# Reordered first-row weight splitting and Q/K projection schedule, with the high half of the layer norm moved to the scalar engine

A Trainium2 kernel in raw Bass, reviewed for correctness before it was run.

## The reference

~~~python
import numpy as np
import jax
import jax.numpy as jnp
def _softmax(x, axis=-1):
    return jax.nn.softmax(x, axis=axis)
def _gelu(x):
    return jax.nn.gelu(x, approximate=True)
def _silu(x):
    return jax.nn.silu(x)
def _sigmoid(x):
    return jax.nn.sigmoid(x)
def _layernorm(x, axis=-1, eps=1e-05):
    m = jnp.mean(x, axis=axis, keepdims=True)
    v = jnp.var(x, axis=axis, keepdims=True)
    return (x - m) / jnp.sqrt(v + eps)
def _scatter_add(tgt, idx, src, axis=0):
    return tgt.at[idx].add(src)
def _segment_sum(src, seg, n):
    return jax.ops.segment_sum(src, seg, n)
kernel_name = 'mk_prb_d1_jaxref_r4_b26716'
def setup_inputs(seed: int=0):
    np.random.seed(seed)
    _w = jnp.asarray
    def _L0_attn_setup():
        import jax, jax.numpy as jnp
        import numpy as np
        import math
        D_MODEL = 512
        NUM_HEADS = 16
        HEAD_DIM = D_MODEL // NUM_HEADS
        key = jax.random.key(seed)
        k_x, k_wqkv, k_bqkv, k_wo, k_bo = jax.random.split(key, 5)
        B, S = (2, 512)
        scale = 1.0 / math.sqrt(D_MODEL)
        return {'x': jax.random.normal(k_x, (B, S, D_MODEL), dtype=jnp.float32), 'w_qkv': jax.random.normal(k_wqkv, (3 * D_MODEL, D_MODEL), dtype=jnp.float32) * scale, 'b_qkv': jax.random.normal(k_bqkv, (3 * D_MODEL,), dtype=jnp.float32) * 0.01, 'w_out': jax.random.normal(k_wo, (D_MODEL, D_MODEL), dtype=jnp.float32) * scale, 'b_out': jax.random.normal(k_bo, (D_MODEL,), dtype=jnp.float32) * 0.01}
    _L0_attn_in = _L0_attn_setup()
    def _L0_ffn_setup():
        import jax, jax.numpy as jnp
        import numpy as np
        HIDDEN = 512
        INTER = 1408
        B, S = (2, 512)
        def _ternary(key, shape):
            return jax.random.randint(key, shape, -1, 2).astype(jnp.float32)
        key = jax.random.key(seed)
        ks = jax.random.split(key, 7)
        x = jax.random.normal(ks[0], (B, S, HIDDEN), dtype=jnp.float32)
        gate_w = _ternary(ks[1], (INTER, HIDDEN))
        up_w = _ternary(ks[2], (INTER, HIDDEN))
        down_w = _ternary(ks[3], (HIDDEN, INTER))
        gate_s = jax.random.uniform(ks[4], (INTER,), minval=0.01, maxval=0.1, dtype=jnp.float32)
        up_s = jax.random.uniform(ks[5], (INTER,), minval=0.01, maxval=0.1, dtype=jnp.float32)
        down_s = jax.random.uniform(ks[6], (HIDDEN,), minval=0.01, maxval=0.1, dtype=jnp.float32)
        return {'x': x, 'gate_w': gate_w, 'up_w': up_w, 'down_w': down_w, 'gate_s': gate_s, 'up_s': up_s, 'down_s': down_s}
    _L0_ffn_in = _L0_ffn_setup()
    _d = {'L0_attn_x': _L0_attn_in['x'], 'L0_attn_w_qkv': _L0_attn_in['w_qkv'], 'L0_attn_b_qkv': _L0_attn_in['b_qkv'], 'L0_attn_w_out': _L0_attn_in['w_out'], 'L0_attn_b_out': _L0_attn_in['b_out'], 'L0_ffn_gate_w': _L0_ffn_in['gate_w'], 'L0_ffn_up_w': _L0_ffn_in['up_w'], 'L0_ffn_down_w': _L0_ffn_in['down_w'], 'L0_ffn_gate_s': _L0_ffn_in['gate_s'], 'L0_ffn_up_s': _L0_ffn_in['up_s'], 'L0_ffn_down_s': _L0_ffn_in['down_s']}
    _x0 = _d['L0_attn_x']
    _d['L0_attn_x'] = jax.random.normal(jax.random.fold_in(jax.random.key(seed), 1), (16, 512, 512), dtype=_x0.dtype)
    del _x0
    return _d
def reference(L0_attn_x, L0_attn_w_qkv, L0_attn_b_qkv, L0_attn_w_out, L0_attn_b_out, L0_ffn_gate_w, L0_ffn_up_w, L0_ffn_down_w, L0_ffn_gate_s, L0_ffn_up_s, L0_ffn_down_s):
    def _L0_attn_ref(x, w_qkv, b_qkv, w_out, b_out):
        import jax, jax.numpy as jnp
        import numpy as np
        import math
        D_MODEL = 512
        NUM_HEADS = 16
        HEAD_DIM = D_MODEL // NUM_HEADS
        B, S, D = x.shape
        H, Hd = (NUM_HEADS, HEAD_DIM)
        qkv = jnp.einsum('bsd,ed->bse', x, w_qkv) + b_qkv
        qkv = qkv.reshape(B, S, 3, H, Hd)
        q = jnp.transpose(qkv[:, :, 0], (0, 2, 1, 3))
        k = jnp.transpose(qkv[:, :, 1], (0, 2, 1, 3))
        v = jnp.transpose(qkv[:, :, 2], (0, 2, 1, 3))
        scores = jnp.einsum('bhqd,bhkd->bhqk', q, k) / math.sqrt(Hd)
        causal = jnp.triu(jnp.full((S, S), -jnp.inf, dtype=scores.dtype), k=1)
        scores = scores + causal[None, None]
        attn = jax.nn.softmax(scores, axis=-1)
        out = jnp.einsum('bhqk,bhkd->bhqd', attn, v)
        out = jnp.transpose(out, (0, 2, 1, 3)).reshape(B, S, D)
        return jnp.einsum('bsd,ed->bse', out, w_out) + b_out
    def _L0_ffn_ref(x, gate_w, up_w, down_w, gate_s, up_s, down_s):
        import jax, jax.numpy as jnp
        import numpy as np
        HIDDEN = 512
        INTER = 1408
        B, S = (2, 512)
        def _ternary(key, shape):
            return jax.random.randint(key, shape, -1, 2).astype(jnp.float32)
        b, s, h = x.shape
        xf = x.reshape(b * s, h)
        g = jnp.einsum('th,ih->ti', xf, gate_w) * gate_s
        u = jnp.einsum('th,ih->ti', xf, up_w) * up_s
        hdn = jax.nn.silu(g) * u
        out = jnp.einsum('ti,hi->th', hdn, down_w) * down_s
        return out.reshape(b, s, -1)
    x = L0_attn_x
    xn = _layernorm(x, axis=-1)
    x = x + _L0_attn_ref(xn, L0_attn_w_qkv, L0_attn_b_qkv, L0_attn_w_out, L0_attn_b_out) + _L0_ffn_ref(xn, L0_ffn_gate_w, L0_ffn_up_w, L0_ffn_down_w, L0_ffn_gate_s, L0_ffn_up_s, L0_ffn_down_s)
    return x
_drawn_inputs = setup_inputs
def setup_inputs(seed=0):
    import zlib
    import numpy as np
    out = dict(_drawn_inputs(seed))
    spreads = {}
    factors = {'L0_attn_b_qkv': 8.0, 'L0_attn_b_out': 8.0}
    for name, (base, spread) in spreads.items():
        noise = np.random.default_rng([zlib.crc32(name.encode()), seed]).standard_normal(out[name].shape)
        drawn = base * np.exp(spread * noise) if base else spread * noise
        out[name] = jnp.asarray(drawn.astype(out[name].dtype))
    for name, factor in factors.items():
        out[name] = (out[name] * factor).astype(out[name].dtype)
    return out
~~~

## The kernel before

This version passed the check below.

Parts that the change does not touch are left out, as marked.

~~~python
from contextlib import ExitStack
import math
import concourse.bass as bass
from concourse import mybir
F32 = mybir.dt.float32
F16 = mybir.dt.float16
I32 = mybir.dt.int32
ALU = mybir.AluOpType
ACT = mybir.ActivationFunctionType
AX = mybir.AxisListType.X
ABSMAX = bass.bass_isa.ReduceOp.absmax
P = 128
B, S, D = 16, 512, 512
H, HD = 16, 32
FF = 1408
EPS = 1e-5
DC = D // P
TT = S // P
NT = FF // P
QK = 2 * D // P
E3 = 3 * D
HG = P // HD
KQ = 3 * HD
MROWS = 2
KS_ROWS = KQ + MROWS
MSCALE = 1024.0
BIGHALF = 32768.0
OW = 66
HSHIFT = 2.0 ** -7
PW = 1280
POFF = [0, 512, 1024, 896]
AOFF = [(4, 0), (2, 256), (4, 128), (3, 0)]
PARTS = dict(v=3, q=3, k=3, g=2, u=2)
QK_BEFORE = {0: 1, 2: 2, 4: 3}
ITEMS = [("v", 2), ("v", 3)]
for f in range(NT):
    if f in QK_BEFORE:
        ITEMS += [("q", QK_BEFORE[f]), ("k", QK_BEFORE[f])]
    ITEMS += [("g", f), ("u", f)]
STEPS = range(-1, H + 1)
PLACES = {-1: (3, 3, 2)} | {s: (2, 1, 1) for s in range(H - 1)}
def lay_out():
    parts = [(n, k) for n, (kind, _) in enumerate(ITEMS) for k in range(PARTS[kind])]
    placed, ends = {}, {}
    for step, counts in PLACES.items():
        for place, count in enumerate(counts):
            placed[step, place], parts = parts[:count], parts[count:]
            for n, k in placed[step, place]:
                if k == PARTS[ITEMS[n][0]] - 1:
                    ends.setdefault((step, place), []).append(n)
    assert not parts
    return placed, ends
PLACED, ENDS = lay_out()
def qk_count(kind, t):
    return 2 * t + (kind == "k") + 1
STACK_DMAS = 6
PER = dict(
# ... lines 58 to 63 left out
    ffn_scaled=TT, both_added=TT, out_added=TT,
    ln_stats=TT, ln_moments=TT, ln_vareps=1, ln_norm=TT, ln_hi=TT, ln_lo=TT, ln_rstd=1,
    masked=H, p_lo=H, ones_set=1, x_plus_bias=TT,
    stacked0=16 * STACK_DMAS * DC, stacked1=16 * STACK_DMAS * DC, stacked2=16 * STACK_DMAS * DC,
    stacked3=16 * STACK_DMAS * DC, x_loaded=16, res_loaded=16 * TT,
    out_stored=16 * TT,
)
LN_SEMS = {"ln_stats", "ln_moments", "ln_vareps", "ln_norm", "ln_hi", "ln_lo", "ln_rstd", "x_loaded",
           "x_turned", "x_t_done"}
QKV, GATE, UP, OUT, DOWN = range(5)
WIDTHS = [E3, FF, FF, D, D]
CHUNKS = [DC, DC, DC, DC, NT]
WB = 512
BLOCKS = [c * w // WB for c, w in zip(CHUNKS, WIDTHS)]
FIRST_BLOCK = [sum(BLOCKS[:i]) for i in range(5)]
GROUP, LAG = 2, 4
GROUPS = [[(FIRST_BLOCK[i] + j, min(GROUP, BLOCKS[i] - j)) for j in range(0, BLOCKS[i], GROUP)]
          for i in range(5)]
MAX_COL = {QKV: 0, "hidden": 1, GATE: 2, UP: 3, OUT: 4, DOWN: 5, "bias": 6}
# ... lines 83 to 86 left out
def block_program(nc, x, w_qkv_t, b_qkv, w_out_t, b_out, gate_t, up_t, down_t, gate_s, up_s, down_s, out):
    with ExitStack() as ctx:
        def sb(name, shape, dt=F32):
            return ctx.enter_context(nc.sbuf_tensor(name, shape, dt))
# ... lines 91 to 126 left out
        ps = ctx.enter_context(nc.psum_tensor("ps", [P, 8, 512], F32))
# ... lines 128 to 148 left out
        res = area(o_vv, 2 * TT * D).bitcast(F32).rearrange("p (t n) -> p t n", t=TT)
        x_in = area(o_p, 2 * TT * D).bitcast(F32).rearrange("p (t n) -> p t n", t=TT)
        x_hl = area(o_p + 2 * TT * D, 2 * TT * D).rearrange("p (w t n) -> p w t n", w=2, t=TT)
        def h_t(w, f, toks=slice(0, S)):
            return h_all[:, NT - 1 - f, w, toks]
# ... lines 154 to 164 left out
        sem = {n: ctx.enter_context(nc.semaphore(n)) for n in PER}
        weights_loaded = [ctx.enter_context(nc.semaphore(f"weights_loaded{i}")) for i in range(5)]
        smalls_loaded = ctx.enter_context(nc.semaphore("smalls_loaded"))
        part_max_found = [ctx.enter_context(nc.semaphore(f"part_max_found{i}")) for i in range(5)]
        max_found = ctx.enter_context(nc.semaphore("max_found"))
        batch_ready = ctx.enter_context(nc.semaphore("batch_ready"))
        max_reduced = ctx.enter_context(nc.semaphore("max_reduced"))
        scaling = ctx.enter_context(nc.semaphore("scaling"))
        qkv_scaled = ctx.enter_context(nc.semaphore("qkv_scaled"))
        ffn_in_scaled = ctx.enter_context(nc.semaphore("ffn_in_scaled"))
        outs_scaled = ctx.enter_context(nc.semaphore("outs_scaled"))
        w_hi_done = ctx.enter_context(nc.semaphore("w_hi_done"))
        w_lo_done = ctx.enter_context(nc.semaphore("w_lo_done"))
        lo_found = ctx.enter_context(nc.semaphore("lo_found"))
        flags_done = ctx.enter_context(nc.semaphore("flags_done"))
        consts_done = ctx.enter_context(nc.semaphore("consts_done"))
        wait_over = {e: ctx.enter_context(nc.semaphore(f"wait_over_{e}")) for e in ("dve", "pool", "sp")}
        block = ctx.enter_context(nc.Block())
        N_CONSTS = 8
        N_QKV_SCALED = 7
        N_FFN_IN_SCALED = 4
        SPLIT_AT_START = {-1: (GATE, range(0, 4)), 0: (UP, range(0, 3))}
        SPLIT_AT_END = {-1: (GATE, range(4, 6)), 0: (UP, range(3, 6)), 5: (OUT, range(0, 1)), 6: (OUT, range(1, 2))}
        SPLIT_AT_END |= {s: (DOWN, range(s - 7, s - 6)) for s in range(7, 11)} | {11: (DOWN, range(4, 6))}
        FFN_FLAG_STEP = 1
        OUT_MAX_STEP = 2
        DOWN_MAX_STEPS = [3, 4, 5]
        OUTS_SPLIT = {4: (OUT, range(2)), 5: (DOWN, range(0, 2)), 6: (DOWN, range(2, 4)), 7: (DOWN, range(4, 6))}
        @block.sync
        def _(sp):
            sp.dma_start(x_in, x[0].rearrange("(t p) n -> p t n", p=P)).then_inc(sem["x_loaded"], 16)
            def load(i):
                sp.dma_start(float32_of(FIRST_BLOCK[i], BLOCKS[i]).rearrange("p (c n) -> p c n", c=CHUNKS[i]),
                             sources[i].rearrange("(c p) n -> p c n", p=P)).then_inc(weights_loaded[i], 16)
            for dst, src in [
                (bqk[:, :], b_qkv[0:2 * D].rearrange("(t p) -> p t", p=P)),
                (bv_bc[:, :], b_qkv[2 * D:E3].partition_broadcast(P)),
                (gs[:, :], gate_s.rearrange("(t p) -> p t", p=P)),
                (us[:, :], up_s.rearrange("(t p) -> p t", p=P)),
                (bout_bc[:, :], b_out.partition_broadcast(P)),
                (downs_bc[:, :], down_s.partition_broadcast(P)),
            ]:
                sp.dma_start(dst, src, allow_slow_non_contiguous=True).then_inc(smalls_loaded, 16)
            for i in (QKV, GATE, UP, OUT, DOWN):
                load(i)
            def row(b, last):
                for t in range(DC):
                    for j in range(HG):
                        name = f"stacked{j}"
                        if t:
                            sp.wait_ge(sem[name], at(b, name, 16 * STACK_DMAS * t)).then_inc(wait_over["sp"], 1)
                        for side, dst in enumerate([qs, ks]):
                            if j == 0:
# ... lines 218 to 225 left out
                if not last:
                    sp.dma_start(x_in, x[b + 1].rearrange("(t p) n -> p t n", p=P)).then_inc(sem["x_loaded"], 16)
                for t in range(TT):
                    sp.dma_start(res[:, t, :], x[b].rearrange("(t p) n -> p t n", p=P)[:, t, :])\
# ... lines 230 to 240 left out
        def _(pe):
            def mm(o, l, r, start, stop):
                return nc.tensor.matmul(o, lhsT=l, rhs=r, start=start, stop=stop, skip_group_check=True)
            def turn_x(b):
                pe.wait_ge(sem["ln_lo"], at(b, "ln_lo", TT))
                if not (isinstance(b, int) and b == 0):
                    pe.wait_ge(sem["attn_t_done"], at(b - 1, "attn_t_done", DC))
# ... lines 248 to 258 left out
            def ffn_weights_ready():
                pe.wait_ge(w_lo_done, groups_until(UP))
                pe.wait_ge(flags_done, 1)
                has_lo["gate, up"] = pe.value_load(lo_flag[0:1, 0:1].bitcast(I32))
            def out_weights_ready():
                pe.wait_ge(w_lo_done, groups_until(DOWN))
                pe.wait_ge(flags_done, 2)
                has_lo["down"] = pe.value_load(lo_flag[0:1, 1:2].bitcast(I32))
            def row(b, first, last_row):
# ... lines 268 to 332 left out
                def scores_for_max(s, val):
                    name = f"stacked{s % HG}"
                    pe.wait_ge(sem[name], at(b, name, 16 * STACK_DMAS * (s // HG + 1)))
                    if s == 0:
                        if not first:
# ... lines 338 to 416 left out
                def project(t):
# ... lines 418 to 421 left out
                    for k, (a, v) in enumerate([(0, 0), (1, 0), (0, 1)]):
                        for c in range(DC):
                            last = mm(ps[:, t, :], o_t[:, c, v, toks], weight(OUT, a, c, slice(0, D)),
                                      k == 0 and c == 0, k == 2 and c == DC - 1)
                    last.then_inc(sem["proj_ready"], 1)
                values(H - 2)
# ... lines 428 to 435 left out
                project(0)
                project(1)
                if not last_row:
                    turn_x(b + 1)
                project(2)
                project(3)
            row(0, True, False)
            with pe.Fori(1, B - 1) as b:
                row(b, False, False)
            row(B - 1, False, True)
        @block.scalar
        def _(act):
            def split_hi(i, groups):
                for n in groups:
                    done = groups_until(i - 1) + n
                    if done >= 2:
                        act.wait_ge(w_lo_done, done - 1)
                    block, count = GROUPS[i][n]
                    nc.scalar.activation(part_of(0, block, count),
                                         float32_of(block, count).rearrange("p (j n) -> p j n", n=WB), ACT.Copy,
                                         scale=inv[:, MAX_COL[i]:MAX_COL[i] + 1]).then_inc(w_hi_done, 1)
            act.wait_ge(qkv_scaled, 1)
            split_hi(QKV, range(len(GROUPS[QKV])))
            def keep_x(b, first):
                if not first:
                    act.wait_ge(sem["up_ready"], at(b - 1, "up_ready", NT))
                for c in range(DC):
                    act.wait_ge(sem["x_turned"], at(b, "x_turned", c + 1))
                    nc.scalar.copy(x_t[:, c, :, :].rearrange("p w n -> p (w n)"),
                                   ps[:, 4 + c, :].bitcast(F16)).then_inc(sem["x_t_done"], 1)
            keep_x(0, True)
            act.wait_ge(qkv_scaled, N_QKV_SCALED)
            def row(b, first, last_row):
                def qk_hi(bank, kind, t):
                    n = qk_count(kind, t)
                    act.wait_ge(sem["qk_ready"], at(b, "qk_ready", n))
                    tile = t + (DC if kind == "k" else 0)
                    nc.scalar.activation(stage[:, t % 2, int(kind == "k"), 0, :], ps[:, bank, :], ACT.Identity,
                                         bias=bqk[:, tile:tile + 1]).then_inc(sem["qk_hi"], 1)
                def v_hi(t):
                    act.wait_ge(sem["v_biased"], at(b, "v_biased", t + 1))
                    if t == 0 and not (isinstance(b, int) and b == 0):
                        act.wait_ge(sem["out_stored"], at(b - 1, "out_stored", 16 * TT))
                    nc.scalar.copy(vv[:, t, :, 0:HD], hidden_tmp[:, t % 2, :].rearrange("p (h d) -> p h d", h=H))\
                        .then_inc(sem["v_hi"], 1)
                def tanh(bank, f):
                    act.wait_ge(sem["gate_ready"], at(b, "gate_ready", f + 1))
                    if f < 2:
                        act.wait_ge(sem["v_lo"], at(b, "v_lo", TT - 1 + f))
                    else:
                        act.wait_ge(sem["h_lo"], at(b, "h_lo", f - 1))
                    nc.scalar.activation(hidden_tmp[:, f % 2, :], ps[:, bank, :], ACT.Tanh,
                                         scale=tanh_scale[:, f:f + 1]).then_inc(sem["tanh_done"], 1)
                def h_hi(f):
                    act.wait_ge(sem["hidden"], at(b, "hidden", f + 1))
                    nc.scalar.copy(h_t(0, f), hidden_tmp[:, f % 2, :]).then_inc(sem["h_hi"], 1)
                def first_read(step, place):
                    for n in ENDS.get((step, place), []):
                        kind, i = ITEMS[n]
                        if kind in "qk":
                            qk_hi(6 + n % 2, kind, i)
                        elif kind == "g":
                            tanh(6 + n % 2, i)
                def second_read(step, place):
                    for n in ENDS.get((step, place), []):
                        kind, i = ITEMS[n]
                        if kind == "v":
                            v_hi(i)
# ... lines 504 to 509 left out
                for step in STEPS:
                    nxt, val = step + 1, step - 1
                    first_read(step - 1, 2)
                    if 0 <= step < H:
                        act.wait_ge(sem["masked"], at(b, "masked", step + 1))
                        if step >= 2:
                            act.wait_ge(sem["pv_ready"], at(b, "pv_ready", step - 1))
                        nc.scalar.copy(ph[step % 2], p32[step % 2]).then_inc(sem["p_hi"], 1)
                    if 0 <= val:
                        act.wait_ge(sem["pv_ready"], at(b, "pv_ready", val + 1))
                        if val:
                            act.wait_ge(sem["o_sum"], at(b, "o_sum", val))
                        nc.scalar.copy(o_lo_sb[:, :, :], ps[:, 5, 0:TT * OW].rearrange(
                            "p (t w) -> p t w", t=TT)[:, :, HD + 2:OW]).then_inc(sem["o_lo_part"], 1)
                    if first and step in SPLIT_AT_START:
                        act.wait_ge(ffn_in_scaled, N_FFN_IN_SCALED)
                        split_hi(*SPLIT_AT_START[step])
                    if nxt < H:
                        act.wait_ge(sem["max_rows_ready"], at(b, "max_rows_ready", nxt + 1))
                        nc.scalar.copy(qs[KQ:KS_ROWS, nxt, :], ps[0:MROWS, 3, :]).then_inc(sem["max_stored"], 1)
                    first_read(step, 0)
                    second_read(step - 1, 2)
                    second_read(step, 0)
                    first_read(step, 1)
                    if nxt < H:
                        act.wait_ge(sem["scores_ready"], at(b, "scores_ready", nxt + 1))
                        if nxt >= 2:
                            act.wait_ge(sem["p_lo"], at(b, "p_lo", nxt - 1))
                        nc.scalar.activation(p32[nxt % 2], ps_flat[:, 0:PW], ACT.Exp,
                                             scale=cst[:, 0:1]).then_inc(sem["exp_done"], 1)
                    second_read(step, 1)
                    if first and step in SPLIT_AT_END:
                        if SPLIT_AT_END[step][0] == OUT:
                            act.wait_ge(outs_scaled, 3)
                        split_hi(*SPLIT_AT_END[step])
                for c in range(DC):
                    act.wait_ge(sem["attn_turned"], at(b, "attn_turned", c + 1))
                    if c == 0:
                        act.wait_ge(sem["scores_ready"], at(b, "scores_ready", H))
                    nc.scalar.copy(o_t[:, c, :, :].rearrange("p w n -> p (w n)"),
                                   ps[:, 4 + c, :].bitcast(F16)).then_inc(sem["attn_t_done"], 1)
                if not last_row:
                    keep_x(b + 1, False)
            row(0, True, False)
            with act.Fori(1, B - 1) as b:
                row(b, False, False)
            row(B - 1, False, True)
        @block.vector
        def _(dve):
            v = nc.vector
            def reduce_max(i, part, parts):
                first, end = BLOCKS[i] * part // parts, BLOCKS[i] * (part + 1) // parts
                col = MAX_COL[i]
                dve.wait_ge(weights_loaded[i], 16)
                v.tensor_reduce(part_max[:, part:part + 1], float32_of(FIRST_BLOCK[i] + first, end - first), AX,
                                ALU.max, apply_absolute_value=True).then_inc(part_max_found[i], 1)
                if part == parts - 1:
                    dve.wait_ge(part_max_found[i], parts)
                    v.tensor_reduce(amax[:, col:col + 1], part_max[:, 0:parts], AX, ALU.max)\
                        .then_inc(max_found if i == QKV else batch_ready, 1)
                    dve.wait_ge(max_found if i == QKV else batch_ready, [5, 2, 3, 4, 5][i])
            def power_of_two(cols, count, done):
                v.tensor_scalar(amax_all[:, cols], amax_all[:, cols], 2.0 ** -60, None, ALU.max).then_inc(scaling, 1)
                dve.wait_ge(scaling, count + 1)
                v.tensor_scalar(two[:, cols].bitcast(I32), amax_all[:, cols].bitcast(I32), 0x7F800000, None,
# ... lines 575 to 577 left out
                dve.wait_ge(done, 3)
            def split_lo(i, groups):
                for n in groups:
                    dve.wait_ge(w_hi_done, groups_until(i - 1) + n + 1)
                    block, count = GROUPS[i][n]
                    v.scalar_tensor_tensor(out=part_of(1, block, count),
                                           in0=float32_of(block, count).rearrange("p (j n) -> p j n", n=WB),
                                           scalar=inv[:, MAX_COL[i]:MAX_COL[i] + 1], in1=part_of(0, block, count),
                                           op0=ALU.mult, op1=ALU.subtract).then_inc(w_lo_done, 1)
            def find_lo(col, first_block, n, count):
                v.tensor_reduce(lo_block[:, 0:n], part_of(1, first_block, n).bitcast(I32), AX, ALU.max,
                                apply_absolute_value=True).then_inc(lo_found, 1)
                dve.wait_ge(lo_found, count + 1)
                v.tensor_reduce(lo_max[:, col:col + 1], lo_block[:, 0:n], AX, ALU.max,
                                apply_absolute_value=True).then_inc(lo_found, 1)
            def prepare_qkv():
                dve.wait_ge(smalls_loaded, 16 * 6)
                hid, bias = MAX_COL["hidden"], MAX_COL["bias"]
                v.tensor_tensor(h_scale[:, :], gs[:, :], us[:, :], ALU.mult).then_inc(max_found, 1)
                v.tensor_reduce(amax[:, bias:bias + 1], bqk[:, :], AX, ALU.max, apply_absolute_value=True)\
                    .then_inc(max_found, 1)
# ... lines 599 to 603 left out
                reduce_max(QKV, 0, 1)
                v.tensor_tensor(amax[:, 0:1], amax[:, 0:1], amax[:, bias:bias + 1], ALU.max).then_inc(max_found, 1)
                dve.wait_ge(max_found, 6)
                v.tensor_tensor(amax[:, 0:1], amax[:, 0:1], amax[:, bias + 1:bias + 2], ALU.max)\
                    .then_inc(batch_ready, 1)
                dve.wait_ge(max_reduced, 1)
                power_of_two(slice(0, 2), 0, qkv_scaled)
                split_lo(QKV, range(len(GROUPS[QKV])))
                v.tensor_scalar(bqk[:, :], bqk[:, :], inv[:, 0:1], None, ALU.mult).then_inc(qkv_scaled, 1)
                v.tensor_scalar(bv_bc[:, :], bv_bc[:, :], inv[:, 0:1], None, ALU.mult).then_inc(qkv_scaled, 1)
                v.tensor_scalar(h_scale[:, :], h_scale[:, :], inv[:, hid:hid + 1], HSHIFT, ALU.mult, ALU.mult)\
                    .then_inc(qkv_scaled, 1)
                v.tensor_scalar(cst[:, 0:1], two[:, 0:1], two[:, 0:1], 1.0 / math.sqrt(HD), ALU.mult, ALU.mult)\
                    .then_inc(qkv_scaled, 1)
                dve.wait_ge(qkv_scaled, N_QKV_SCALED)
                reduce_max(GATE, 0, 1)
            def scale_ffn_in():
                dve.wait_ge(max_reduced, 2)
                power_of_two(slice(2, 4), 2, ffn_in_scaled)
                v.tensor_scalar(tanh_scale[:, :], gs[:, :], two[:, 2:3], 0.5, ALU.mult, ALU.mult)\
                    .then_inc(ffn_in_scaled, 1)
            def scale_outs():
                dve.wait_ge(max_reduced, 3)
                power_of_two(slice(4, 6), 4, outs_scaled)
                v.tensor_tensor(cst[:, 1:2], two[:, 0:1], two[:, 4:5], ALU.mult).then_inc(outs_scaled, 1)
                v.tensor_scalar(cst[:, 2:3], two[:, 1:2], two[:, 2:3], 0.5 / HSHIFT, ALU.mult, ALU.mult)\
                    .then_inc(outs_scaled, 1)
                dve.wait_ge(outs_scaled, 5)
                v.tensor_scalar(cst[:, 2:3], cst[:, 2:3], two[:, 3:4], two[:, 5:6], ALU.mult, ALU.mult)\
                    .then_inc(outs_scaled, 1)
                dve.wait_ge(outs_scaled, 6)
            def layernorm(b, first):
                dve.wait_ge(sem["x_loaded"], at(b, "x_loaded", 16))
                for t in range(TT):
                    v.bn_stats(stats[:, t, :], x_in[:, t, :]).then_inc(sem["ln_stats"], 1)
                for t in range(TT):
                    dve.wait_ge(sem["ln_stats"], at(b, "ln_stats", t + 1)).then_inc(wait_over["dve"], 1)
                    v.bn_aggr(moments[:, t, :], stats[:, t, :]).then_inc(sem["ln_moments"], 1)
                dve.wait_ge(sem["ln_moments"], at(b, "ln_moments", TT))
                v.tensor_scalar(vareps[:, :], moments[:, :, 1], EPS, None, ALU.add).then_inc(sem["ln_vareps"], 1)
            def normalise(b, t):
                dve.wait_ge(sem["ln_rstd"], at(b, "ln_rstd", 1))
                v.tensor_scalar(x_in[:, t, :], x_in[:, t, :], moments[:, t, 0:1], rstd[:, t:t + 1],
                                ALU.subtract, ALU.mult).then_inc(sem["ln_norm"], 1)
                dve.wait_ge(sem["ln_norm"], at(b, "ln_norm", t + 1))
                v.tensor_copy(x_hl[:, 0, t, :], x_in[:, t, :]).then_inc(sem["ln_hi"], 1)
                dve.wait_ge(sem["ln_hi"], at(b, "ln_hi", t + 1))
                v.tensor_tensor(x_hl[:, 1, t, :], x_in[:, t, :], x_hl[:, 0, t, :], ALU.subtract)\
                    .then_inc(sem["ln_lo"], 1)
            layernorm(0, True)
            for t in range(TT):
                normalise(0, t)
            prepare_qkv()
            def row(b, first, last_row):
                def qk_lo(bank, kind, t):
                    n = qk_count(kind, t)
                    dve.wait_ge(sem["qk_hi"], at(b, "qk_hi", n))
                    tile = t + (DC if kind == "k" else 0)
                    v.scalar_tensor_tensor(out=stage[:, t % 2, int(kind == "k"), 1, :], in0=ps[:, bank, :],
                                           scalar=bqk[:, tile:tile + 1],
                                           in1=stage[:, t % 2, int(kind == "k"), 0, :],
                                           op0=ALU.add, op1=ALU.subtract).then_inc(sem["qk_lo"], 1)
                def v_bias(bank, t):
                    dve.wait_ge(sem["v_ready"], at(b, "v_ready", t + 1))
# ... lines 668 to 671 left out
                def v_lo(t):
                    dve.wait_ge(sem["v_hi"], at(b, "v_hi", t + 1))
                    v.tensor_tensor(vv[:, t, :, HD + 2:OW],
                                    hidden_tmp[:, t % 2, :].rearrange("p (h d) -> p h d", h=H),
                                    vv[:, t, :, 0:HD], ALU.subtract).then_inc(sem["v_lo"], 1)
                def gated(bank, f):
                    dve.wait_ge(sem["tanh_done"], at(b, "tanh_done", f + 1))
                    v.scalar_tensor_tensor(out=hidden_tmp[:, f % 2, :], in0=hidden_tmp[:, f % 2, :], scalar=1.0,
                                           in1=ps[:, bank, :], op0=ALU.add, op1=ALU.mult).then_inc(sem["gated"], 1)
                def hidden(bank, f):
                    dve.wait_ge(sem["gated"], at(b, "gated", f + 1))
                    dve.wait_ge(sem["up_ready"], at(b, "up_ready", f + 1))
                    v.scalar_tensor_tensor(out=hidden_tmp[:, f % 2, :], in0=hidden_tmp[:, f % 2, :],
                                           scalar=h_scale[:, f:f + 1], in1=ps[:, bank, :], op0=ALU.mult,
                                           op1=ALU.mult).then_inc(sem["hidden"], 1)
                def h_lo(f):
                    dve.wait_ge(sem["h_hi"], at(b, "h_hi", f + 1))
                    v.tensor_tensor(h_t(1, f), hidden_tmp[:, f % 2, :], h_t(0, f), ALU.subtract)\
                        .then_inc(sem["h_lo"], 1)
                def first_read(step, place):
                    for n in ENDS.get((step, place), []):
                        kind, i = ITEMS[n]
                        bank = 6 + n % 2
                        if kind == "v":
# ... lines 696 to 709 left out
                def row_max(s):
                    for n, qts in enumerate([(3,), (0, 2), (1,)]):
                        dve.wait_ge(sem["max_scores_ready"], at(b, "max_scores_ready", 3 * s + n + 1))
                        for qt in qts:
                            bank, col = AOFF[qt]
                            v.tensor_reduce(minus_max[:, qt:qt + 1], ps[:, bank, col:col + (qt + 1) * P], AX,
                                            ALU.max, negate=True).then_inc(sem["block_max"], 1)
                    dve.wait_ge(sem["block_max"], at(b, "block_max", 4 * s + 4))
                    v.tensor_scalar(max_hl[:, :, 0], minus_max[:, :], 1.0 / MSCALE, None, ALU.mult)\
# ... lines 719 to 723 left out
                def attention_out(h):
# ... lines 725 to 736 left out
                    dve.wait_ge(sem["o_hi"], at(b, "o_hi", h + 1))
                    v.tensor_tensor(o_hl[:, 1, :, cols], o_tmp[:, :, :], o_hl[:, 0, :, cols], ALU.subtract)\
                        .then_inc(sem["o_lo"], 1)
                    dve.wait_ge(sem["o_lo"], at(b, "o_lo", h + 1))
                qk_lo(0, "q", 0)
                if first:
                    reduce_max(UP, 0, 3)
                qk_lo(1, "k", 0)
                if first:
                    reduce_max(UP, 1, 3)
                for t in range(2):
                    v_bias(4 + t, t)
                for t in range(2):
                    v_lo(t)
                if first:
                    reduce_max(UP, 2, 3)
                for step in STEPS[:-2]:
                    nxt, val = step + 1, step - 1
                    row_max(nxt)
                    if first and step in SPLIT_AT_START:
                        if step == -1:
                            scale_ffn_in()
                        split_lo(*SPLIT_AT_START[step])
                    if first and step == FFN_FLAG_STEP:
                        dve.wait_ge(w_lo_done, groups_until(UP))
                        find_lo(0, FIRST_BLOCK[GATE], BLOCKS[GATE] + BLOCKS[UP], 0)
                    first_read(step - 1, 2)
                    second_read(step - 1, 1)
                    if 0 <= val:
                        attention_out(val)
                    first_read(step, 0)
                    second_read(step - 1, 2)
                    first_read(step, 1)
                    second_read(step, 0)
                    if first and step == OUT_MAX_STEP:
                        reduce_max(OUT, 0, 1)
                    if first and step in DOWN_MAX_STEPS:
                        reduce_max(DOWN, DOWN_MAX_STEPS.index(step), len(DOWN_MAX_STEPS))
                    if first and step == DOWN_MAX_STEPS[-1]:
                        scale_outs()
                    if first and step in SPLIT_AT_END:
                        split_lo(*SPLIT_AT_END[step])
                    if first and step == max(SPLIT_AT_END):
                        dve.wait_ge(w_lo_done, groups_until(DOWN))
                        find_lo(1, FIRST_BLOCK[DOWN], BLOCKS[DOWN], 2)
                first_read(H - 2, 2)
                second_read(H - 2, 1)
                second_read(H - 2, 2)
                attention_out(H - 2)
                def combine(t):
                    dve.wait_ge(sem["proj_ready"], at(b, "proj_ready", t + 1))
                    v.scalar_tensor_tensor(out=ffn_out[:, t, :], in0=ps[:, t, :], scalar=cst[:, 1:2],
                                           in1=ffn_out[:, t, :], op0=ALU.mult, op1=ALU.add)\
                        .then_inc(sem["both_added"], 1)
                    dve.wait_ge(sem["both_added"], at(b, "both_added", t + 1))
                    dve.wait_ge(sem["x_plus_bias"], at(b, "x_plus_bias", t + 1))
                    v.tensor_tensor(res[:, t, :], res[:, t, :], ffn_out[:, t, :], ALU.add)\
                        .then_inc(sem["out_added"], 1)
                for t in range(TT):
                    if t == 3 and not last_row:
                        for i in range(TT):
                            normalise(b + 1, i)
                    dve.wait_ge(sem["down_ready"], at(b, "down_ready", t + 1))
                    if t == 0:
                        dve.wait_ge(sem["scores_ready"], at(b, "scores_ready", H))
                    v.scalar_tensor_tensor(out=ffn_out[:, t, :], in0=ps[:, t, :], scalar=cst[:, 2:3],
                                           in1=downs_bc[:, :], op0=ALU.mult, op1=ALU.mult)\
                        .then_inc(sem["ffn_scaled"], 1)
                    if t == 0:
                        attention_out(H - 1)
                    if t == 2 and not last_row:
                        layernorm(b + 1, False)
                for t in range(TT):
                    if t == 0:
# ... lines 811 to 817 left out
        def _(pool):
# ... lines 819 to 839 left out
            def rstd_of(b):
                pool.wait_ge(sem["ln_vareps"], at(b, "ln_vareps", 1))
                g.tensor_tensor(rstd[:, :], vareps[:, :], minus_half[:, :], ALU.pow).then_inc(sem["ln_rstd"], 1)
            rstd_of(0)
            pool.wait_ge(consts_done, N_CONSTS - 1)
# ... lines 845 to 848 left out
            def row(b, first, last_row):
                if not (isinstance(b, int) and b == 0):
                    pool.wait_ge(sem["out_stored"], at(b - 1, "out_stored", 16 * TT))
                edge = vv[:, :, :, HD:HD + 2].rearrange("p k h w -> p (k h) w")
                pool.wait_ge(sem["x_t_done"], at(b, "x_t_done", DC)).then_inc(wait_over["pool"], 1)
                g.memset(edge[:, :, 1:2], 0.0)
                g.memset(edge[:, :, 0:1], 1.0).then_inc(sem["ones_set"], 1)
                def p_lo(s):
                    pool.wait_ge(sem["p_hi"], at(b, "p_hi", s + 1))
                    if s >= 2:
                        pool.wait_ge(sem["pv_ready"], at(b, "pv_ready", s - 1))
                    g.tensor_tensor(pl[s % 2], p32[s % 2], ph[s % 2], ALU.subtract).then_inc(sem["p_lo"], 1)
                for s in range(H + 1):
                    if first and s == 0:
                        pool.wait_ge(sem["ones_set"], 1)
                        all_max(slice(2, 4), 3)
                    if first and s in (FFN_FLAG_STEP + 1, DOWN_MAX_STEPS[-1] + 1, max(SPLIT_AT_END) + 2):
                        pool.wait_ge(sem["masked"], s)
                    if first and s == FFN_FLAG_STEP + 1:
                        all_lo(0, 2)
                    if first and s == DOWN_MAX_STEPS[-1] + 1:
                        all_max(slice(4, 6), 5)
                    if first and s == max(SPLIT_AT_END) + 2:
                        all_lo(1, 4)
                    if s >= 1:
                        p_lo(s - 1)
                    if s < H:
                        pool.wait_ge(sem["exp_done"], at(b, "exp_done", s + 1)).then_inc(wait_over["pool"], 1)
                        blocks = p32_blocks[s % 2]
                        g.affine_select(out=blocks, in_=blocks, compare_op=ALU.is_ge, fill=0.0, base=0,
                                        pattern=[[0, 3], [1, P]], channel_multiplier=-1)
                        part = p32[s % 2][:, POFF[3]:POFF[3] + P]
                        g.affine_select(out=part, in_=part, compare_op=ALU.is_ge, fill=0.0, base=0,
                                        pattern=[[1, P]], channel_multiplier=-1).then_inc(sem["masked"], 1)
                if not last_row:
# ... lines 884 to 892 left out
def kernel(L0_attn_x, L0_attn_w_qkv, L0_attn_b_qkv, L0_attn_w_out, L0_attn_b_out, L0_ffn_gate_w, L0_ffn_up_w,
# ... lines 894 to 906 left out
    args = {k: nc.dram_tensor(k, a.shape, F32, kind="ExternalInput").ap() for k, a in arrays.items()}
    out = nc.dram_tensor("out", (B, S, D), F32, kind="ExternalOutput").ap()
# ... lines 909 to 912 left out
~~~

## The change

The change spreads the one-time weight preparation of row 0 more evenly over the attention steps. Q/K tile 2 is projected earlier, the gate and up splits shift by one step, and the out/down maxima are found earlier. The out/down splits get their own table, in which the scalar engine makes the high parts one step ahead of the vector engine's low parts. The fp16 high half of the normalised input moves from the vector to the scalar engine, so the vector engine can normalise all four tiles back to back.

~~~diff
--- before.py
+++ after.py
@@ -30,13 +30,13 @@
 PW = 1280
 POFF = [0, 512, 1024, 896]
 AOFF = [(4, 0), (2, 256), (4, 128), (3, 0)]
 PARTS = dict(v=3, q=3, k=3, g=2, u=2)
-QK_BEFORE = {0: 1, 2: 2, 4: 3}
+QK_BEFORE = {0: (1, 2), 4: (3,)}
 ITEMS = [("v", 2), ("v", 3)]
 for f in range(NT):
     if f in QK_BEFORE:
-        ITEMS += [("q", QK_BEFORE[f]), ("k", QK_BEFORE[f])]
+        ITEMS += [(kind, t) for t in QK_BEFORE[f] for kind in "qk"]
     ITEMS += [("g", f), ("u", f)]
 STEPS = range(-1, H + 1)
 PLACES = {-1: (3, 3, 2)} | {s: (2, 1, 1) for s in range(H - 1)}
 def lay_out():
@@ -182,14 +182,15 @@
         block = ctx.enter_context(nc.Block())
         N_CONSTS = 8
         N_QKV_SCALED = 7
         N_FFN_IN_SCALED = 4
-        SPLIT_AT_START = {-1: (GATE, range(0, 4)), 0: (UP, range(0, 3))}
-        SPLIT_AT_END = {-1: (GATE, range(4, 6)), 0: (UP, range(3, 6)), 5: (OUT, range(0, 1)), 6: (OUT, range(1, 2))}
-        SPLIT_AT_END |= {s: (DOWN, range(s - 7, s - 6)) for s in range(7, 11)} | {11: (DOWN, range(4, 6))}
-        FFN_FLAG_STEP = 1
-        OUT_MAX_STEP = 2
-        DOWN_MAX_STEPS = [3, 4, 5]
+        SPLIT_AT_START = {-1: (GATE, range(0, 3)), 0: (GATE, range(3, 6)), 1: (UP, range(0, 3))}
+        SPLIT_AT_END = {1: (UP, range(3, 6))}
+        FFN_FLAG_STEP = 2
+        OUTS_SPLIT = {5: (OUT, range(0, 1)), 6: (OUT, range(1, 2))}
+        OUTS_SPLIT |= {s: (DOWN, range(s - 7, s - 6)) for s in range(7, 11)} | {11: (DOWN, range(4, 6))}
+        OUT_MAX_STEP = 0
+        DOWN_MAX_STEPS = [2, 3, 4]
         OUTS_SPLIT = {4: (OUT, range(2)), 5: (DOWN, range(0, 2)), 6: (DOWN, range(2, 4)), 7: (DOWN, range(4, 6))}
         @block.sync
         def _(sp):
             sp.dma_start(x_in, x[0].rearrange("(t p) n -> p t n", p=P)).then_inc(sem["x_loaded"], 16)
@@ -444,8 +445,12 @@
                 row(b, False, False)
             row(B - 1, False, True)
         @block.scalar
         def _(act):
+            def ln_hi(b):
+                for t in range(TT):
+                    act.wait_ge(sem["ln_norm"], at(b, "ln_norm", t + 1))
+                    nc.scalar.copy(x_hl[:, 0, t, :], x_in[:, t, :]).then_inc(sem["ln_hi"], 1)
             def split_hi(i, groups):
                 for n in groups:
                     done = groups_until(i - 1) + n
                     if done >= 2:
@@ -453,8 +458,9 @@
                     block, count = GROUPS[i][n]
                     nc.scalar.activation(part_of(0, block, count),
                                          float32_of(block, count).rearrange("p (j n) -> p j n", n=WB), ACT.Copy,
                                          scale=inv[:, MAX_COL[i]:MAX_COL[i] + 1]).then_inc(w_hi_done, 1)
+            ln_hi(0)
             act.wait_ge(qkv_scaled, 1)
             split_hi(QKV, range(len(GROUPS[QKV])))
             def keep_x(b, first):
                 if not first:
@@ -469,8 +475,10 @@
                 def qk_hi(bank, kind, t):
                     n = qk_count(kind, t)
                     act.wait_ge(sem["qk_ready"], at(b, "qk_ready", n))
                     tile = t + (DC if kind == "k" else 0)
+                    if t >= 2:
+                        act.wait_ge(sem["stacked3"], at(b, "stacked3", 16 * STACK_DMAS * (t - 1)))
                     nc.scalar.activation(stage[:, t % 2, int(kind == "k"), 0, :], ps[:, bank, :], ACT.Identity,
                                          bias=bqk[:, tile:tile + 1]).then_inc(sem["qk_hi"], 1)
                 def v_hi(t):
                     act.wait_ge(sem["v_biased"], at(b, "v_biased", t + 1))
@@ -538,18 +546,20 @@
                         nc.scalar.activation(p32[nxt % 2], ps_flat[:, 0:PW], ACT.Exp,
                                              scale=cst[:, 0:1]).then_inc(sem["exp_done"], 1)
                     second_read(step, 1)
                     if first and step in SPLIT_AT_END:
-                        if SPLIT_AT_END[step][0] == OUT:
-                            act.wait_ge(outs_scaled, 3)
                         split_hi(*SPLIT_AT_END[step])
+                    if first and step + 1 in OUTS_SPLIT:
+                        act.wait_ge(outs_scaled, 3)
+                        split_hi(*OUTS_SPLIT[step + 1])
                 for c in range(DC):
                     act.wait_ge(sem["attn_turned"], at(b, "attn_turned", c + 1))
                     if c == 0:
                         act.wait_ge(sem["scores_ready"], at(b, "scores_ready", H))
                     nc.scalar.copy(o_t[:, c, :, :].rearrange("p w n -> p (w n)"),
                                    ps[:, 4 + c, :].bitcast(F16)).then_inc(sem["attn_t_done"], 1)
                 if not last_row:
+                    ln_hi(b + 1)
                     keep_x(b + 1, False)
             row(0, True, False)
             with act.Fori(1, B - 1) as b:
                 row(b, False, False)
@@ -640,20 +650,20 @@
                     dve.wait_ge(sem["ln_stats"], at(b, "ln_stats", t + 1)).then_inc(wait_over["dve"], 1)
                     v.bn_aggr(moments[:, t, :], stats[:, t, :]).then_inc(sem["ln_moments"], 1)
                 dve.wait_ge(sem["ln_moments"], at(b, "ln_moments", TT))
                 v.tensor_scalar(vareps[:, :], moments[:, :, 1], EPS, None, ALU.add).then_inc(sem["ln_vareps"], 1)
-            def normalise(b, t):
+            def normalise(b):
                 dve.wait_ge(sem["ln_rstd"], at(b, "ln_rstd", 1))
-                v.tensor_scalar(x_in[:, t, :], x_in[:, t, :], moments[:, t, 0:1], rstd[:, t:t + 1],
-                                ALU.subtract, ALU.mult).then_inc(sem["ln_norm"], 1)
-                dve.wait_ge(sem["ln_norm"], at(b, "ln_norm", t + 1))
-                v.tensor_copy(x_hl[:, 0, t, :], x_in[:, t, :]).then_inc(sem["ln_hi"], 1)
-                dve.wait_ge(sem["ln_hi"], at(b, "ln_hi", t + 1))
-                v.tensor_tensor(x_hl[:, 1, t, :], x_in[:, t, :], x_hl[:, 0, t, :], ALU.subtract)\
-                    .then_inc(sem["ln_lo"], 1)
+                for t in range(TT):
+                    v.tensor_scalar(x_in[:, t, :], x_in[:, t, :], moments[:, t, 0:1], rstd[:, t:t + 1],
+                                    ALU.subtract, ALU.mult).then_inc(sem["ln_norm"], 1)
+                for t in range(TT):
+                    dve.wait_ge(sem["ln_norm"], at(b, "ln_norm", t + 1))
+                    dve.wait_ge(sem["ln_hi"], at(b, "ln_hi", t + 1))
+                    v.tensor_tensor(x_hl[:, 1, t, :], x_in[:, t, :], x_hl[:, 0, t, :], ALU.subtract)\
+                        .then_inc(sem["ln_lo"], 1)
             layernorm(0, True)
-            for t in range(TT):
-                normalise(0, t)
+            normalise(0)
             prepare_qkv()
             def row(b, first, last_row):
                 def qk_lo(bank, kind, t):
                     n = qk_count(kind, t)
@@ -775,9 +785,11 @@
                     if first and step == DOWN_MAX_STEPS[-1]:
                         scale_outs()
                     if first and step in SPLIT_AT_END:
                         split_lo(*SPLIT_AT_END[step])
-                    if first and step == max(SPLIT_AT_END):
+                    if first and step in OUTS_SPLIT:
+                        split_lo(*OUTS_SPLIT[step])
+                    if first and step == max(OUTS_SPLIT):
                         dve.wait_ge(w_lo_done, groups_until(DOWN))
                         find_lo(1, FIRST_BLOCK[DOWN], BLOCKS[DOWN], 2)
                 first_read(H - 2, 2)
                 second_read(H - 2, 1)
@@ -793,10 +805,9 @@
                     v.tensor_tensor(res[:, t, :], res[:, t, :], ffn_out[:, t, :], ALU.add)\
                         .then_inc(sem["out_added"], 1)
                 for t in range(TT):
                     if t == 3 and not last_row:
-                        for i in range(TT):
-                            normalise(b + 1, i)
+                        normalise(b + 1)
                     dve.wait_ge(sem["down_ready"], at(b, "down_ready", t + 1))
                     if t == 0:
                         dve.wait_ge(sem["scores_ready"], at(b, "scores_ready", H))
                     v.scalar_tensor_tensor(out=ffn_out[:, t, :], in0=ps[:, t, :], scalar=cst[:, 2:3],
@@ -861,15 +872,15 @@
                 for s in range(H + 1):
                     if first and s == 0:
                         pool.wait_ge(sem["ones_set"], 1)
                         all_max(slice(2, 4), 3)
-                    if first and s in (FFN_FLAG_STEP + 1, DOWN_MAX_STEPS[-1] + 1, max(SPLIT_AT_END) + 2):
+                    if first and s in (FFN_FLAG_STEP + 1, DOWN_MAX_STEPS[-1] + 1, max(OUTS_SPLIT) + 2):
                         pool.wait_ge(sem["masked"], s)
                     if first and s == FFN_FLAG_STEP + 1:
                         all_lo(0, 2)
                     if first and s == DOWN_MAX_STEPS[-1] + 1:
                         all_max(slice(4, 6), 5)
-                    if first and s == max(SPLIT_AT_END) + 2:
+                    if first and s == max(OUTS_SPLIT) + 2:
                         all_lo(1, 4)
                     if s >= 1:
                         p_lo(s - 1)
                     if s < H:
~~~

## The check

The check is the build for the chip, then a run in the instruction-level simulator with its race detector on. The run must end, and the outputs must be finite and agree with the reference within bounds. The ways it can end:

A. it passes
B. a data race: two accesses to the same memory (SBUF, PSUM or DRAM) that nothing orders, a PSUM bank conflict among them
C. a semaphore race: a wait that different increments can meet, or an increment or clear that is not ordered with a wait and can change what the wait sees
D. deadlock or hang: instructions wait on each other for ever, whether the build finds the cycle, the simulator stops, or the run times out
E. NaN or inf turns up in an output or on the way
F. wrong values: finite, but they differ from the reference by more than the check allows
G. a read of memory that was never written or still holds another tile's data, or an access out of bounds
H. the build refuses the kernel: no space, an operand or instruction that the hardware rules do not allow, or a check of the builder such as low-precision accumulation
I. the chip stops the program with an error

## The review, before the run

**Least trusted: `OUTS_SPLIT` and the `outs_scaled` wait.** The patch builds a table with keys 5 to 11. The unchanged line below it then rebinds the name: `OUTS_SPLIT = {4: (OUT, range(2)), 5: (DOWN, range(0, 2)), ...}`. The live keys are therefore 4 to 7.

The scalar engine uses the table one step early: `if first and step + 1 in OUTS_SPLIT: act.wait_ge(outs_scaled, 3)`. With key 4, ACT waits at the end of its step 3.

The only producer of `outs_scaled` is `scale_outs()`. DVE calls it when `step == DOWN_MAX_STEPS[-1]`, which is step 4, near the end of the body. To get there, DVE must first run `first_read(3, 2)` and `attention_out(3)`.

- **`attention_out(3)`**: it consumes `o_lo_sb`, since ACT guards the rewrite of that buffer with `o_sum`. ACT writes `o_lo_sb` for val = 3 in its own step 4, through `.then_inc(sem["o_lo_part"], 1)`.
- **`first_read(3, 2)`**: parts 0–7 fall in step -1, and step s holds parts 8+4s to 11+4s. g1 is parts 22–23, so it ends at (3, 2). `gated` needs `tanh_done` >= 2. ACT runs that tanh in `first_read(step - 1, 2)`, the first statement of its step 4.

So ACT at the end of step 3 waits for DVE's step 4, and DVE in step 4 waits for ACT's step 4. Nothing else increments `outs_scaled`. Pool can reach s = 5 because `masked` gets to 5, but `all_max(slice(4, 6), 5)` then lacks the fifth `batch_ready`, which comes from the last DOWN part in DVE step 4. PE and SP starve afterwards.

With the discarded table (first key 5), ACT would wait at the end of step 4, and the chain would close as it did before at step 5.

**Gate/up preparation.**
- Group order stays GATE 0–2, 3–5, then UP 0–2, 3–5, identical on ACT and DVE, so the `w_hi_done`/`w_lo_done` counts agree.
- g0 now begins at (2, 1). The flag is found in DVE step 2 and reduced by Pool at s = 3, a consistent one-step shift.
- The call site of `ffn_weights_ready` is not shown. If it were tied to an old step, the result would also be a stall.

**Maxima.** OUT at step 0 gives `batch_ready` 4, after UP's 3. DOWN at steps 2–4 gives 5. `part_max` is reused only after the previous final reduction has been waited for.

**Item layout.** There are 6 + 18 + 44 = 68 parts and 8 + 15·4 = 68 places. Items still come in pairs, so `6 + n % 2` alternates as before.

**`stage` reuse for t = 2.** q2 now ends at (1, 1). PE should by then have waited for `stacked0` to `stacked2` through `scores_for_max(0..2)`, and `qk_ready` carries that order to ACT. The new `stacked3` wait for 96 covers the fourth group. SP issues t = 1 on `stacked3` only after that semaphore reaches 96, so other increments cannot satisfy the wait. For t = 3 the wait is 192, also sound.

**Layer norm split.**
- ACT waits for `ln_norm` t+1 before reading `x_in`. DVE waits for both `ln_norm` and `ln_hi` before the subtraction.
- Each semaphore has one incrementing engine and four increments per row.
- At the row end, ACT reaches `ln_hi(b + 1)` after the `attn_turned` copies. These need `attention_out(H - 1)`, which DVE runs at t = 0, before `normalise(b + 1)` at t = 3. No cycle there.

**Numerics and build.** The copy to fp16 is the same arithmetic on another engine, and the subtraction stays on the vector engine. Shapes, dtypes and allocations do not change.

The stall is in row 0, well before any output is stored. No race turned up in the visible code on the path to it.

Chances: A 3%, B 3%, C 2%, D 89%, E 0.5%, F 1%, G 0.5%, H 0.5%, I 0.5%.

Forecast: D

## The result

The version deadlocked.

~~~text
DeadlockException: Deadlock detected!
simulate(): machine quiescent with 22 timeline(s) still parked — deadlock:
  core 0 I-151: parked on SemWait { wait: SyncWait { sync_type: semaphore, id: 122, ant_name: Some("qk_lo"), wait_mode: sem_ge_imm, wait_value: Some(7), wait_reg: None }, receive_overhead_ns: 0 }
  core 0 I-5261: parked on SemWait { wait: SyncWait { sync_type: semaphore, id: 174, ant_name: Some("outs_scaled"), wait_mode: sem_ge_imm, wait_value: Some(3), wait_reg: None }, receive_overhead_ns: 4 }
  core 0 I-6419: parked on SemWait { wait: SyncWait { sync_type: semaphore, id: 118, ant_name: Some("tanh_done"), wait_mode: sem_ge_imm, wait_value: Some(2), wait_reg: None }, receive_overhead_ns: 7 }
  core 0 I-6421: parked on DeviceAcquire { device: Engine { engine: DVE, component: WAIT_STAGE }, role: OTHER, parts: DeviceParts { mask: 65535, mode: 0 } }
  core 0 I-6422: parked on DeviceAcquire { device: Engine { engine: DVE, component: WAIT_STAGE }, role: OTHER, parts: DeviceParts { mask: 65535, mode: 0 } }
  core 0 I-6424: parked on DeviceAcquire { device: Engine { engine: DVE, component: WAIT_STAGE }, role: OTHER, parts: DeviceParts { mask: 65535, mode: 0 } }
  core 0 I-6426: parked on DeviceAcquire { device: Engine { engine: DVE, component: WAIT_STAGE }, role: OTHER, parts: DeviceParts { mask: 65535, mode: 0 } }
  core 0 I-6428: parked on DeviceAcquire { device: Engine { engine: DVE, component: WAIT_STAGE }, role: OTHER, parts: DeviceParts { mask: 65535, mode: 0 } }
  core 0 I-6431: parked on DeviceAcquire { device: Engine { engine: DVE, component: WAIT_STAGE }, role: OTHER, parts: DeviceParts { mask: 65535, mode: 0 } }
  core 0 I-8123: parked on SemWait { wait: SyncWait { sync_type: semaphore, id: 169, ant_name: Some("batch_ready"), wait_mode: sem_ge_imm, wait_value: Some(5), wait_reg: None }, receive_overhead_ns: 35 }
  core 0 I-8126: parked on DeviceAcquire { device: Engine { engine: Pool, component: WAIT_STAGE }, role: OTHER, parts: DeviceParts { mask: 65535, mode: 0 } }
  core 0 I-8536: parked on DeviceAcquire { device: Engine { engine: Pool, component: WAIT_STAGE }, role: OTHER, parts: DeviceParts { mask: 65535, mode: 0 } }
  core 0 I-968: parked on DeviceAcquire { device: Engine { engine: PE, component: WAIT_STAGE }, role: OTHER, parts: DeviceParts { mask: 65535, mode: 0 } }
  core 0 I-968: parked on SemWait { wait: SyncWait { sync_type: semaphore, id: 128, ant_name: Some("gated"), wait_mode: sem_ge_imm, wait_value: Some(2), wait_reg: None }, receive_overhead_ns: 29 }
[cut]
~~~

## The repair

A later version passed the same check. Against the failing version:

~~~diff
--- before.py
+++ after.py
@@ -184,19 +184,18 @@
         N_QKV_SCALED = 7
         N_FFN_IN_SCALED = 4
         SPLIT_AT_START = {-1: (GATE, range(0, 3)), 0: (GATE, range(3, 6)), 1: (UP, range(0, 3))}
         SPLIT_AT_END = {1: (UP, range(3, 6))}
         FFN_FLAG_STEP = 2
         OUTS_SPLIT = {5: (OUT, range(0, 1)), 6: (OUT, range(1, 2))}
         OUTS_SPLIT |= {s: (DOWN, range(s - 7, s - 6)) for s in range(7, 11)} | {11: (DOWN, range(4, 6))}
         OUT_MAX_STEP = 0
         DOWN_MAX_STEPS = [2, 3, 4]
-        OUTS_SPLIT = {4: (OUT, range(2)), 5: (DOWN, range(0, 2)), 6: (DOWN, range(2, 4)), 7: (DOWN, range(4, 6))}
         @block.sync
         def _(sp):
             sp.dma_start(x_in, x[0].rearrange("(t p) n -> p t n", p=P)).then_inc(sem["x_loaded"], 16)
             def load(i):
                 sp.dma_start(float32_of(FIRST_BLOCK[i], BLOCKS[i]).rearrange("p (c n) -> p c n", c=CHUNKS[i]),
                              sources[i].rearrange("(c p) n -> p c n", p=P)).then_inc(weights_loaded[i], 16)
             for dst, src in [
                 (bqk[:, :], b_qkv[0:2 * D].rearrange("(t p) -> p t", p=P)),
                 (bv_bc[:, :], b_qkv[2 * D:E3].partition_broadcast(P)),
~~~

## Why

The cause is two assignments to one name, together with an ACT lookup made one step early. The change writes a new table: `OUTS_SPLIT = {5: (OUT, range(0, 1)), 6: (OUT, range(1, 2))}` plus the DOWN keys 7 to 11. Three lines lower stands an unchanged line, `OUTS_SPLIT = {4: (OUT, range(2)), 5: (DOWN, range(0, 2)), ...}`, which rebinds the name. The live keys are 4 to 7. In the printed code of the earlier version nothing reads that name, so the line had no effect there.

Code order of the two engines in row 0:

- **ACT, the first waiter.** `if first and step + 1 in OUTS_SPLIT:` holds first at step 3. ACT then executes `act.wait_ge(outs_scaled, 3)` at the end of step 3, with only `split_hi(*OUTS_SPLIT[step + 1])` after it in that step. The first engine work of its step 4 is `first_read(step - 1, 2)`.
- **DVE, the holder of `outs_scaled`.** `scale_outs()` runs only when `step == DOWN_MAX_STEPS[-1]`, now 4, late in that step. Earlier in step 4 comes `first_read(step - 1, 2)`.

What ends at (3, 2) can be counted. The items v2, v3, q1, k1, q2, k2 take parts 0–17, g0 takes 18–19, u0 takes 20–21 and g1 takes 22–23. Step -1 places 8 parts and each later step 4, so step 3 holds parts 20–23 and part 23 falls at place 2. DVE's `first_read(3, 2)` is therefore `gated` for f = 1, which waits for `tanh_done` at 2 (part of the body of DVE's `first_read` is left out; the wait in the log agrees). The second tanh is the one at the top of ACT's step 4.

So ACT, in step 3, waits for an increment late in DVE's step 4. DVE, earlier in that step, waits for ACT's step 4.

The log shows both ends: `outs_scaled` at 3 and `tanh_done` at 2. DVE also has a wait for `outs_scaled` at 3 in `power_of_two`, but DVE is parked earlier, at `tanh_done`, so the parked one is ACT's. All keys use the value 3. Since the second tanh has not completed and key 4 is the only one met by step 3, the wait belongs to step 3.

The rest follows. Pool waits for `batch_ready` at 5, which the last DOWN part in DVE's step 4 would give. PE waits for `gated` at 2. SP waits for `qk_lo` at 7, the count for q tile 3.

The repair deletes the rebinding line and nothing else, and that version passed. The table with first key 5 becomes live, so ACT first waits at the end of step 4. By then it has issued its step 4 reads, and DVE can reach `scale_outs()`. The cycle is removed, not hidden. The rest of the change (layer norm split, `stacked3` wait, item order, gate and up steps) stayed in place, so none of it had to change. The new item order does put the end of g1 at (3, 2), which is the wait where DVE stopped.

The rebound table covers all 2 OUT and 6 DOWN groups, so its contents are complete. Only its first key is too early for the `step + 1` lookup. Moving its keys to 5 to 8 would probably also break the cycle; not run. The evidence does not settle whether DVE would next have blocked in `attention_out(3)`, because it stopped before reaching it.

## On a chip

It would hang on a chip as well: the two waits sit in the two engines' own instruction streams, and no other visible line raises `outs_scaled` or `tanh_done`. This rests on the code and on the Trainium skill's "Debugging Trainium Hangs", which gives an unsatisfiable set of semaphore waits as a cause of hangs; no chip run is shown.

## The review in hindsight

The review was right. The deciding step was to read past the added lines to the unchanged one: "The unchanged line below it then rebinds the name". It then put numbers on both sides: ACT's wait at the end of step 3, `scale_outs()` in DVE's step 4, and g1 ending at (3, 2) so that `gated` needs `tanh_done` at 2. The log shows exactly that pair.

It also foresaw Pool short of the fifth `batch_ready`, and said that the discarded table would close the chain. The repaired run bears that out.

Both of its links back to ACT partly rested on lines that are left out, in `attention_out` and in DVE's `first_read`, and DVE stopped before getting to `attention_out(3)`. The `first_read(3, 2)` bullet alone was enough, and the log confirms it. There is no real flaw.

## What to carry to other kernels

When a change introduces a table or constant, search the whole scope for another assignment to the same name, unchanged lines included, and evaluate the value that is live at the point of use.

When one engine's half of a handshake is moved a step earlier, write both engines' statements for that step in program order. Check that the producer, on its way to the increment, needs nothing from the waiter, directly or through other engines, that the waiter issues only after its wait. Here the table with first key 4 deadlocked and the one with first key 5 passed.
